# A change to a kernel

A Trainium2 kernel in Tile. Each change is traced through the code before it is run; then its result is given, and at the end why.

## The reference

~~~python
import numpy as np
import jax
import jax.numpy as jnp
def _softmax(x, axis=-1):
    return jax.nn.softmax(x, axis=axis)
def _gelu(x):
    return jax.nn.gelu(x, approximate=True)
def _silu(x):
    return jax.nn.silu(x)
def _sigmoid(x):
    return jax.nn.sigmoid(x)
def _layernorm(x, axis=-1, eps=1e-05):
    m = jnp.mean(x, axis=axis, keepdims=True)
    v = jnp.var(x, axis=axis, keepdims=True)
    return (x - m) / jnp.sqrt(v + eps)
def _scatter_add(tgt, idx, src, axis=0):
    return tgt.at[idx].add(src)
def _segment_sum(src, seg, n):
    return jax.ops.segment_sum(src, seg, n)
kernel_name = 'mk_adaln_ffn_d1_seqx_r2_eb3615'
def setup_inputs(seed: int=0):
    np.random.seed(seed)
    _w = jnp.asarray
    def _rec_inputs():
        import jax
        import jax.numpy as jnp
        _rk = jax.random.key(seed)
        x = -0.0003929 + 0.9999 * jax.random.normal(jax.random.fold_in(_rk, 1), (4, 1024, 512), jnp.float32)
        _lenS = 1024 - jax.random.randint(jax.random.fold_in(_rk, 7), (4,), 0, max(1, 1024 // 4) + 1, jnp.int32)
        _lenS2 = 1024 - jax.random.randint(jax.random.fold_in(_rk, 8), (4,), 0, max(1, 1024 // 4) + 1, jnp.int32)
        itok_B_0_63 = jax.random.randint(jax.random.fold_in(_rk, 11), (4,), 0, 64, jnp.int32)
        return (x, itok_B_0_63)
    x, itok_B_0_63 = _rec_inputs()
    def _L0_cond_setup():
        import jax, jax.numpy as jnp
        import numpy as np
        NUM_CATEGORIES = 64
        INPUT_DIM = 512
        HIDDEN_DIM = 512
        B = 128
        S = 64
        key = jax.random.key(seed)
        kx, kc, kw = jax.random.split(key, 3)
        x = jax.random.normal(kx, (B, S, INPUT_DIM), dtype=jnp.float32)
        cat_ids = jax.random.randint(kc, (B,), 0, NUM_CATEGORIES, dtype=jnp.int32)
        W = 0.02 * jax.random.normal(kw, (NUM_CATEGORIES, INPUT_DIM, HIDDEN_DIM), dtype=jnp.float32)
        b = jnp.zeros((NUM_CATEGORIES, HIDDEN_DIM), dtype=jnp.float32)
        return {'x': x, 'cat_ids': cat_ids, 'W': W, 'b': b}
    _L0_cond_all = _L0_cond_setup()
    _L0_cond_in = {k: v for k, v in _L0_cond_all.items() if k in ('W', 'b')}
    del _L0_cond_all
    def _L0_ffn_setup():
        import math
        import jax, jax.numpy as jnp
        import numpy as np
        B, S, D, F, E = (8, 1024, 512, 2048, 8)
        CAPACITY_FACTOR = 1.0
        key = jax.random.key(seed)
        k1, k2, k3, k4 = jax.random.split(key, 4)
        x = jax.random.normal(k1, (B, S, D), dtype=jnp.float32)
        Wr = jax.random.normal(k2, (D, E), dtype=jnp.float32) * (1.0 / math.sqrt(D))
        W1 = jax.random.normal(k3, (E, D, F), dtype=jnp.float32) * (1.0 / math.sqrt(D))
        W2 = jax.random.normal(k4, (E, F, D), dtype=jnp.float32) * (1.0 / math.sqrt(F))
        return {'x': x, 'Wr': Wr, 'W1': W1, 'W2': W2}
    _L0_ffn_all = _L0_ffn_setup()
    _L0_ffn_in = {k: v for k, v in _L0_ffn_all.items() if k in ('Wr', 'W1', 'W2')}
    del _L0_ffn_all
    return {'x': x, 'itok_B_0_63': itok_B_0_63, 'L0_cond_W': _L0_cond_in['W'], 'L0_cond_b': _L0_cond_in['b'], 'L0_ffn_Wr': _L0_ffn_in['Wr'], 'L0_ffn_W1': _L0_ffn_in['W1'], 'L0_ffn_W2': _L0_ffn_in['W2']}
def reference(x, itok_B_0_63, L0_cond_W, L0_cond_b, L0_ffn_Wr, L0_ffn_W1, L0_ffn_W2):
    import jax
    import jax.numpy as jnp
    def _L0_cond_ref(x, cat_ids, W, b):
        import jax, jax.numpy as jnp
        import numpy as np
        NUM_CATEGORIES = 64
        INPUT_DIM = 512
        HIDDEN_DIM = 512
        B = 128
        S = 64
        selected_W = W[cat_ids]
        selected_b = b[cat_ids]
        out = jnp.einsum('bsd,bdh->bsh', x, selected_W) + selected_b[:, None, :]
        return out
    def _L0_ffn_ref(x, Wr, W1, W2):
        import math
        import jax, jax.numpy as jnp
        import numpy as np
        B, S, D, F, E = (8, 1024, 512, 2048, 8)
        CAPACITY_FACTOR = 1.0
        b, s, d = x.shape
        t = b * s
        cap = max(math.ceil(t * CAPACITY_FACTOR / E), 1)
        xf = x.reshape(t, d)
        probs = jax.nn.softmax(xf.astype(jnp.float32) @ Wr, axis=-1)
        eidx = jnp.argmax(probs, axis=-1)
        p_tok = jnp.take_along_axis(probs, eidx[:, None], axis=1)[:, 0]
        onehot = jax.nn.one_hot(eidx, E, dtype=jnp.int32)
        rank_all = jnp.cumsum(onehot, axis=0) - onehot
        rank = jnp.take_along_axis(rank_all, eidx[:, None], axis=1)[:, 0]
        keep = rank < cap
        slot = jnp.where(keep, rank, cap)
        dispatch = jnp.zeros((E, cap + 1), dtype=jnp.int32).at[eidx, slot].set(jnp.arange(t, dtype=jnp.int32))
        valid = jnp.zeros((E, cap + 1), dtype=bool).at[eidx, slot].set(keep)
        dispatch = dispatch[:, :cap]
        valid = valid[:, :cap]
        xe = xf[dispatch]
        h = jnp.maximum(jnp.einsum('ecd,edf->ecf', xe, W1), 0.0)
        ye = jnp.einsum('ecf,efd->ecd', h, W2)
        pe = p_tok[dispatch]
        ye = ye * (pe * valid.astype(ye.dtype))[:, :, None]
        y = jnp.zeros((t, d), dtype=x.dtype).at[dispatch.reshape(-1)].add(ye.reshape(E * cap, d).astype(x.dtype))
        return y.reshape(b, s, d)
    x = x + _L0_ffn_ref(_L0_cond_ref(x, itok_B_0_63, L0_cond_W, L0_cond_b), L0_ffn_Wr, L0_ffn_W1, L0_ffn_W2)
    return x
_drawn_inputs = setup_inputs
def setup_inputs(seed=0):
    import zlib
    import numpy as np
    out = dict(_drawn_inputs(seed))
    spreads = {'L0_cond_b': (0.0, 0.1)}
    factors = {}
    for name, (base, spread) in spreads.items():
        noise = np.random.default_rng([zlib.crc32(name.encode()), seed]).standard_normal(out[name].shape)
        drawn = base * np.exp(spread * noise) if base else spread * noise
        out[name] = jnp.asarray(drawn.astype(out[name].dtype))
    for name, factor in factors.items():
        out[name] = (out[name] * factor).astype(out[name].dtype)
    return out
~~~

## The kernel

This version passes the check below.

~~~python
from contextlib import ExitStack
import concourse.bass as bass
import concourse.tile as tile
from concourse import mybir
from concourse.masks import make_identity, make_upper_triangular
from concourse._compat import with_exitstack
F32 = mybir.dt.float32
I32 = mybir.dt.int32
AF = mybir.ActivationFunctionType
ALU = mybir.AluOpType
AX = mybir.AxisListType
PSUM = bass.MemoryType.PSUM
DRAM = bass.MemoryType.DRAM
P = 128
FAR = 8192.0
@with_exitstack
def kernel_body(
    ctx: ExitStack,
    tc: tile.TileContext,
    x: bass.AP,
    cat: bass.AP,
    cond_w: bass.AP,
    cond_b: bass.AP,
    wr: bass.AP,
    w1: bass.AP,
    w2: bass.AP,
    out: bass.AP,
):
    nc = tc.nc
    B, S, D = x.shape
    NCAT = cond_w.shape[0]
    E, _, F = w1.shape
    T = B * S
    CAP = -(-T // E)
    KC = D // P
    NT = T // P
    GT = S // P
    XT = 4
    SC = CAP // P
    FB = 4
    NFB = F // (FB * P)
    NS = E * SC
    xf = x.rearrange("b s d -> (b s) d")
    of = out.rearrange("b s d -> (b s) d")
    const = ctx.enter_context(tc.tile_pool(name="const", bufs=1))
    dram = ctx.enter_context(tc.tile_pool(name="dram", bufs=1, space=DRAM))
    w1p = ctx.enter_context(tc.tile_pool(name="w1p", bufs=6))
    w2p = ctx.enter_context(tc.tile_pool(name="w2p", bufs=5))
    cat_sb = const.tile([1, B], I32, name="cat_sb")
    nc.sync.dma_start(out=cat_sb, in_=cat.unsqueeze(0))
    wr_sb = const.tile([P, KC, E], F32, name="wr_sb")
    nc.scalar.dma_start(out=wr_sb, in_=wr.rearrange("(kc p) e -> p kc e", p=P))
    ident = const.tile([P, P], F32, name="ident")
    make_identity(nc, ident)
    before = const.tile([P, P], F32, name="before")
    make_upper_triangular(nc, before, diag=False)
    ones = const.tile([P, P], F32, name="ones")
    nc.gpsimd.memset(ones, 1.0)
    def counted(name, shape, pattern, base=0, per_partition=0):
        whole = const.tile(shape, I32, name=f"{name}_i")
        nc.gpsimd.iota(whole, pattern=pattern, base=base, channel_multiplier=per_partition)
        real = const.tile(shape, F32, name=name)
        nc.vector.tensor_copy(real, whole)
        return real
    lane = counted("lane", [P, P], [[1, P]])
    tok = counted("tok", [P, NT], [[P, NT]], per_partition=1)
    first = counted("first", [P, E], [[-1, E]], base=E)
    steps = counted("steps", [P, SC + 1], [[P, SC + 1]])
    tok_far = const.tile([P, NT], F32, name="tok_far")
    nc.vector.tensor_scalar(tok_far, tok, FAR, None, ALU.add)
    carry = const.tile([P, E], F32, name="carry")
    nc.vector.memset(carry, 0.0)
    xc_dram = dram.tile([T, D], F32, name="xc_dram")
    table = const.tile([P, 3, NS], F32, name="table")
    src_row = const.tile([P, NS], I32, name="src_row")
    dst_row = const.tile([P, NS], I32, name="dst_row")
    weights = {}
    def load_weights(e, fb):
        a = w1p.tile([P, KC, FB * P], F32, tag="w1", name=f"w1_{e}_{fb}")
        nc.sync.dma_start(
            out=a,
            in_=w1[e, :, fb * FB * P : (fb + 1) * FB * P].rearrange("(kc p) f -> p kc f", p=P),
        )
        b = w2p.tile([P, FB, D], F32, tag="w2", name=f"w2_{e}_{fb}")
        nc.sync.dma_start(
            out=b,
            in_=w2[e, fb * FB * P : (fb + 1) * FB * P, :].rearrange("(fc p) d -> p fc d", p=P),
        )
        weights[e, fb] = (a, b)
    with (
        tc.tile_pool(name="cw", bufs=2) as cwp,
        tc.tile_pool(name="xin", bufs=5) as xin,
        tc.tile_pool(name="xco", bufs=2) as xco,
        tc.tile_pool(name="xt", bufs=3) as xtp,
        tc.tile_pool(name="rt", bufs=2) as rt,
        tc.tile_pool(name="lo", bufs=4) as lop,
        tc.tile_pool(name="ps_t", bufs=2, space=PSUM) as ps_t,
        tc.tile_pool(name="ps_x", bufs=2, space=PSUM) as ps_x,
        tc.tile_pool(name="ps_l", bufs=2, space=PSUM) as ps_l,
        tc.tile_pool(name="ps_r", bufs=1, space=PSUM) as ps_r,
        tc.tile_pool(name="ps_s", bufs=1, space=PSUM) as ps_s,
    ):
        slots = ps_s.tile([P, 3 * NS], F32, name="slots")
        cond, xrows, xT, xc, xcT, logits = {}, {}, {}, {}, {}, {}
        def load_batch(b):
            n = nc.sync.value_load(cat_sb[0:1, b : b + 1], min_val=0, max_val=NCAT - 1)
            w = cwp.tile([P, KC, D], F32, tag="cw", name=f"cw_{b}")
            nc.sync.dma_start(
                out=w,
                in_=cond_w[bass.ds(n, 1), :, :].rearrange("o (kc p) h -> p (o kc) h", p=P),
            )
            bias = cwp.tile([P, D], F32, tag="cb", name=f"cb_{b}")
            nc.sync.dma_start(
                out=bias, in_=cond_b[bass.ds(n, 1), :].to_broadcast([P, D])
            )
            cond[b] = (w, bias)
        def load_x(c):
            t = xin.tile([P, XT, D], F32, tag="x", name=f"x_{c}")
            nc.sync.dma_start(
                out=t,
                in_=xf[c * XT * P : (c + 1) * XT * P, :].rearrange("(j p) d -> p j d", p=P),
            )
            xrows[c] = t
        def transposed(i, src, tag):
            ps = ps_t.tile([P, KC, P], F32, tag="t", name=f"ps_{tag}_{i}")
            for kc in range(KC):
                nc.tensor.transpose(ps[:, kc, :], src[:, kc * P : (kc + 1) * P], ident)
            t = xtp.tile([P, KC, P], F32, tag=tag, name=f"{tag}_{i}")
            nc.scalar.copy(t, ps)
            return t
        def transpose_x(i):
            xT[i] = transposed(i, xrows[i // XT][:, i % XT, :], "xT")
        def linear(i):
            w, bias = cond[i // GT]
            ps = ps_x.tile([P, D], F32, tag="xc", name=f"ps_xc_{i}")
            t = xT.pop(i)
            for kc in range(KC):
                nc.tensor.matmul(
                    ps, lhsT=t[:, kc, :], rhs=w[:, kc, :], start=(kc == 0), stop=(kc == KC - 1)
                )
            c = i // XT
            if i % XT == 0:
                xc[c] = xco.tile([P, XT, D], F32, tag="xc", name=f"xc_{c}")
            nc.vector.tensor_tensor(xc[c][:, i % XT, :], ps, bias, ALU.add)
            if i % XT == XT - 1:
                nc.scalar.dma_start(
                    out=xc_dram[c * XT * P : (c + 1) * XT * P, :].rearrange(
                        "(j p) d -> p j d", p=P
                    ),
                    in_=xc[c],
                )
        def transpose_xc(i):
            xcT[i] = transposed(i, xc[i // XT][:, i % XT, :], "xcT")
        def router(i):
            g, j = divmod(i, GT)
            if j == 0:
                logits[g] = ps_l.tile([P, GT, E], F32, tag="lg", name=f"lg_{g}")
            t = xcT.pop(i)
            for kc in range(KC):
                nc.tensor.matmul(
                    logits[g][:, j, :],
                    lhsT=t[:, kc, :],
                    rhs=wr_sb[:, kc, :],
                    start=(kc == 0),
                    stop=(kc == KC - 1),
                )
        def over_experts(ap):
            return ap.unsqueeze(2).to_broadcast([P, GT, E])
        routed = {}
        def choose(g):
            lg = logits.pop(g)
            top = rt.tile([P, GT], F32, tag="top", name=f"top_{g}")
            nc.vector.tensor_reduce(top, lg, AX.X, ALU.max)
            won = rt.tile([P, GT, E], F32, tag="won", name=f"won_{g}")
            nc.vector.tensor_tensor(won, lg, over_experts(top), ALU.is_equal)
            nc.vector.tensor_tensor(
                won, won, first.unsqueeze(1).to_broadcast([P, GT, E]), ALU.mult
            )
            best = rt.tile([P, GT], F32, tag="best", name=f"best_{g}")
            nc.vector.tensor_reduce(best, won, AX.X, ALU.max)
            hot = rt.tile([P, GT, E], F32, tag="hot", name=f"hot_{g}")
            nc.vector.tensor_tensor(hot, won, over_experts(best), ALU.is_equal)
            ex = rt.tile([P, GT, E], F32, tag="ex", name=f"ex_{g}")
            nc.vector.tensor_tensor(ex, lg, over_experts(top), ALU.subtract)
            nc.scalar.activation(ex, ex, AF.Exp)
            total = rt.tile([P, GT], F32, tag="total", name=f"total_{g}")
            nc.vector.tensor_reduce(total, ex, AX.X, ALU.add)
            prob = rt.tile([P, GT], F32, tag="prob", name=f"prob_{g}")
            nc.vector.reciprocal(prob, total)
            past = rt.tile([P, GT, E], F32, tag="past", name=f"past_{g}")
            nc.vector.tensor_copy(past[:, 0, :], carry)
            for j in range(1, GT):
                nc.vector.tensor_tensor(
                    past[:, j, :], past[:, j - 1, :], hot[:, j - 1, :], ALU.add
                )
            nc.vector.tensor_tensor(carry, past[:, GT - 1, :], hot[:, GT - 1, :], ALU.add)
            routed[g] = (hot, prob, past)
        def rank(g):
            hot, prob, past = routed[g]
            rk = ps_r.tile([P, GT, E], F32, tag="rk", name=f"rk_{g}")
            nc.tensor.matmul(rk, lhsT=before, rhs=hot, start=True, stop=False)
            nc.tensor.matmul(rk, lhsT=ones, rhs=past, start=False, stop=True)
            own = rt.tile([P, GT, E], F32, tag="own", name=f"own_{g}")
            nc.vector.tensor_tensor(own, rk, hot, ALU.mult)
            r = rt.tile([P, GT], F32, tag="r", name=f"r_{g}")
            nc.vector.tensor_reduce(r, own, AX.X, ALU.add)
            ge = rt.tile([P, GT, SC + 1], F32, tag="ge", name=f"ge_{g}")
            nc.vector.tensor_tensor(
                ge,
                r.unsqueeze(2).to_broadcast([P, GT, SC + 1]),
                steps.unsqueeze(1).to_broadcast([P, GT, SC + 1]),
                ALU.is_ge,
            )
            blk = rt.tile([P, GT], F32, tag="blk", name=f"blk_{g}")
            nc.vector.tensor_reduce(blk, ge[:, :, 1:SC], AX.X, ALU.add)
            lo = rt.tile([P, GT], F32, tag="lo", name=f"lo_{g}")
            nc.vector.scalar_tensor_tensor(lo, blk, -float(P), r, ALU.mult, ALU.add)
            at = rt.tile([P, GT, SC], F32, tag="at", name=f"at_{g}")
            nc.vector.tensor_tensor(at, ge[:, :, 0:SC], ge[:, :, 1 : SC + 1], ALU.subtract)
            put = rt.tile([P, GT, 3, NS], F32, tag="put", name=f"put_{g}")
            for e in range(E):
                nc.vector.tensor_tensor(
                    put[:, :, 0, e * SC : (e + 1) * SC],
                    at,
                    hot[:, :, e : e + 1].to_broadcast([P, GT, SC]),
                    ALU.mult,
                )
            for k, value in ((1, tok[:, g * GT : (g + 1) * GT]), (2, prob)):
                nc.vector.tensor_tensor(
                    put[:, :, k, :],
                    put[:, :, 0, :],
                    value.unsqueeze(2).to_broadcast([P, GT, NS]),
                    ALU.mult,
                )
            left = rt.tile([P, GT], I32, tag="left", name=f"left_{g}")
            short = rt.tile([P, GT], F32, tag="short", name=f"short_{g}")
            nc.vector.tensor_copy(short, ge[:, :, SC])
            nc.vector.scalar_tensor_tensor(
                left, short, -FAR, tok_far[:, g * GT : (g + 1) * GT], ALU.mult, ALU.add
            )
            for j in range(GT):
                i = g * GT + j
                nc.gpsimd.indirect_dma_start(
                    out=of,
                    out_offset=bass.IndirectOffsetOnAxis(ap=left[:, j : j + 1], axis=0),
                    in_=xrows[i // XT][:, i % XT, :],
                    in_offset=None,
                    bounds_check=T - 1,
                    oob_is_err=False,
                )
            routed[g] = (lo, put)
        def fill(g):
            lo, put = routed.pop(g)
            for j in range(GT):
                i = g * GT + j
                at = lop.tile([P, P], F32, tag="lane_of", name=f"lane_of_{i}")
                nc.vector.tensor_scalar(at, lane, lo[:, j : j + 1], None, ALU.is_equal)
                nc.tensor.matmul(
                    slots,
                    lhsT=at,
                    rhs=put[:, j, :, :].rearrange("p k n -> p (k n)"),
                    start=(i == 0),
                    stop=(i == NT - 1),
                )
        load_batch(0)
        load_x(0)
        load_x(1)
        later = []
        for i in range(NT + 8):
            if i < NT and i % XT == 0:
                c = i // XT + 2
                if c < NT // XT:
                    if (c * XT) % GT == 0:
                        load_batch(c * XT // GT)
                    load_x(c)
                if 2 <= i // XT < 2 + NFB:
                    load_weights(0, i // XT - 2)
            if i < NT:
                transpose_x(i)
            if 0 <= i - 1 < NT:
                linear(i - 1)
            if 0 <= i - 2 < NT:
                transpose_xc(i - 2)
            if 0 <= i - 3 < NT:
                router(i - 3)
                if (i - 3) % GT == GT - 1:
                    g = (i - 3) // GT
                    choose(g)
                    later += [(i + 2, rank, g), (i + 4, fill, g)]
            for due, f, g in later:
                if due == i:
                    f(g)
        nc.vector.tensor_copy(table.rearrange("p k n -> p (k n)"), slots)
        nc.vector.tensor_copy(src_row, table[:, 1, :])
        far = rt.tile([P, NS], F32, tag="far", name="far")
        nc.vector.tensor_scalar(far, table[:, 1, :], FAR, None, ALU.add)
        nc.vector.scalar_tensor_tensor(dst_row, table[:, 0, :], -FAR, far, ALU.mult, ALU.add)
    xg = ctx.enter_context(tc.tile_pool(name="xg", bufs=SC))
    xr = ctx.enter_context(tc.tile_pool(name="xr", bufs=2 * SC))
    xep = ctx.enter_context(tc.tile_pool(name="xep", bufs=2))
    hp = ctx.enter_context(tc.tile_pool(name="hp", bufs=2))
    yp = ctx.enter_context(tc.tile_pool(name="yp", bufs=4))
    ps_e = ctx.enter_context(tc.tile_pool(name="ps_e", bufs=1, space=PSUM))
    ps_h = ctx.enter_context(tc.tile_pool(name="ps_h", bufs=3, space=PSUM))
    ps_y = ctx.enter_context(tc.tile_pool(name="ps_y", bufs=1, space=PSUM))
    rows, residual, xeT = {}, {}, {}
    def gather(e):
        for c in range(SC):
            n = e * SC + c
            for pool, source, into in ((xg, xc_dram, rows), (xr, xf, residual)):
                t = pool.tile([P, D], F32, tag="rows", name=f"rows_{n}")
                nc.gpsimd.indirect_dma_start(
                    out=t,
                    out_offset=None,
                    in_=source,
                    in_offset=bass.IndirectOffsetOnAxis(ap=src_row[:, n : n + 1], axis=0),
                )
                into[n] = t
    def transpose_rows(e):
        t = xep.tile([P, KC, CAP], F32, tag="xeT", name=f"xeT_{e}")
        for c in range(SC):
            r = rows.pop(e * SC + c)
            ps = ps_e.tile([P, KC, P], F32, tag="t", name=f"ps_e_{e}_{c}")
            for kc in range(KC):
                nc.tensor.transpose(ps[:, kc, :], r[:, kc * P : (kc + 1) * P], ident)
            nc.vector.tensor_copy(t[:, :, c * P : (c + 1) * P], ps)
        xeT[e] = t
    gather(0)
    transpose_rows(0)
    for e in range(E):
        if e + 1 < E:
            gather(e + 1)
        ys = [ps_y.tile([P, D], F32, tag=f"y{c}", name=f"y_{e}_{c}") for c in range(SC)]
        for fb in range(NFB):
            if e + 1 < E:
                load_weights(e + 1, fb)
            a, b = weights.pop((e, fb))
            h = hp.tile([P, FB, CAP], F32, tag="h", name=f"h_{e}_{fb}")
            for fc in range(FB):
                ps = ps_h.tile([P, CAP], F32, tag="h", name=f"ps_h_{e}_{fb}_{fc}")
                for kc in range(KC):
                    nc.tensor.matmul(
                        ps,
                        lhsT=a[:, kc, fc * P : (fc + 1) * P],
                        rhs=xeT[e][:, kc, :],
                        start=(kc == 0),
                        stop=(kc == KC - 1),
                    )
                nc.scalar.activation(h[:, fc, :], ps, AF.Relu)
            if fb == NFB - 1 and e + 1 < E:
                transpose_rows(e + 1)
            for fc in range(FB):
                for c in range(SC):
                    nc.tensor.matmul(
                        ys[c],
                        lhsT=h[:, fc, c * P : (c + 1) * P],
                        rhs=b[:, fc, :],
                        start=(fb == 0 and fc == 0),
                        stop=(fb == NFB - 1 and fc == FB - 1),
                    )
        for c in range(SC):
            n = e * SC + c
            y = yp.tile([P, D], F32, tag="y", name=f"yo_{e}_{c}")
            nc.vector.scalar_tensor_tensor(
                y, ys[c], table[:, 2, n : n + 1], residual.pop(n), ALU.mult, ALU.add
            )
            nc.gpsimd.indirect_dma_start(
                out=of,
                out_offset=bass.IndirectOffsetOnAxis(ap=dst_row[:, n : n + 1], axis=0),
                in_=y,
                in_offset=None,
                bounds_check=T - 1,
                oob_is_err=False,
            )
_INS = ["x", "itok_B_0_63", "L0_cond_W", "L0_cond_b", "L0_ffn_Wr", "L0_ffn_W1", "L0_ffn_W2"]
_OUTS = [((4, 1024, 512), "float32")]
def kernel(**inputs):
    import numpy as _np
    import concourse.bacc as _bacc
    import concourse.tile as _tile
    from concourse import mybir as _mybir
    from concourse.bass_utils import run_bass_kernel_spmd as _run
    nc = _bacc.Bacc("TRN2", target_bir_lowering=False, num_devices=1)
    arrays, args = {}, []
    for name in _INS:
        a = _np.ascontiguousarray(inputs[name])
        arrays[f"in_{name}_dram"] = a
        args.append(
            nc.dram_tensor(
                f"in_{name}_dram", a.shape, _mybir.dt.from_np(a.dtype), kind="ExternalInput"
            ).ap()
        )
    for i, (shape, dtype) in enumerate(_OUTS):
        dt = _mybir.dt.from_np(_np.dtype(dtype))
        args.append(nc.dram_tensor(f"out_{i}_dram", shape, dt, kind="ExternalOutput").ap())
    with _tile.TileContext(nc) as tc:
        kernel_body(tc, *args)
    r = _run(nc, [arrays], core_ids=[0])
    return r.results[0]["out_0_dram"]
~~~

## The check

Each version is built for the chip and then run in the instruction-level simulator with its race detector on. The run must end, and the outputs must be finite and agree with the reference within bounds. A version can fail by a data race, a semaphore race, a deadlock, NaN or inf, wrong values, a read of memory that it has not written, or a refusal by the build. The simulator fills memory that was never written with NaN and refuses most reads of bytes that still belong to an earlier tile. Tile gives a tile its slot at its first write; tiles of one tag take their slots in the order in which the code first writes them, while other ready work may be reordered; a deadlock over slots is found when the kernel is built. The race detector takes semaphore waits and drains, with what follows from them, as order. Queue order serves between TensorE's matmuls and transposes, except in the row-tile case below; on another engine it does not order a compute instruction's write after an earlier compute instruction's read, whatever the distance. It also counts as data races, when nothing orders them, two engines on one PSUM bank and 32-partition quadrant, reads included; two matmuls from different row tiles of one tiling mode into one bank and quadrant; and two Pool instructions in which different Q7 cores both read or both write the same 16 partitions, the cores being counted from each operand's start partition. A wait on an engine's compute instruction covers its earlier compute instructions. Most reads of SBUF or PSUM bytes last written under another tensor's name are refused, padding included.

## Change 1, to the kernel above

~~~diff
--- before.py
+++ after.py
@@ -5,6 +5,7 @@
 from concourse.masks import make_identity, make_upper_triangular
 from concourse._compat import with_exitstack
 F32 = mybir.dt.float32
+BF16 = mybir.dt.bfloat16
 I32 = mybir.dt.int32
 AF = mybir.ActivationFunctionType
 ALU = mybir.AluOpType
@@ -36,22 +37,30 @@
     NT = T // P
     GT = S // P
     XT = 4
+    CT = XT * P
+    CB = GT // XT
     SC = CAP // P
     FB = 4
     NFB = F // (FB * P)
     NS = E * SC
+    Q = 32
+    PC, TC = D, D + 1
+    ROW = D + 2
     xf = x.rearrange("b s d -> (b s) d")
     of = out.rearrange("b s d -> (b s) d")
     const = ctx.enter_context(tc.tile_pool(name="const", bufs=1))
     dram = ctx.enter_context(tc.tile_pool(name="dram", bufs=1, space=DRAM))
-    w1p = ctx.enter_context(tc.tile_pool(name="w1p", bufs=6))
-    w2p = ctx.enter_context(tc.tile_pool(name="w2p", bufs=5))
+    w1p = ctx.enter_context(tc.tile_pool(name="w1p", bufs=3))
+    w2p = ctx.enter_context(tc.tile_pool(name="w2p", bufs=4))
+    def unordered(group, ins):
+        tc.declare_no_dep(ins.ins, group=group, reason="distinct rows")
+        tc.add_to_no_dep_group(group, ins.ins)
     cat_sb = const.tile([1, B], I32, name="cat_sb")
     nc.sync.dma_start(out=cat_sb, in_=cat.unsqueeze(0))
-    wr_sb = const.tile([P, KC, E], F32, name="wr_sb")
-    nc.scalar.dma_start(out=wr_sb, in_=wr.rearrange("(kc p) e -> p kc e", p=P))
     ident = const.tile([P, P], F32, name="ident")
     make_identity(nc, ident)
+    zeros = const.tile([P, ROW], F32, name="zeros")
+    nc.gpsimd.memset(zeros, 0.0)
     before = const.tile([P, P], F32, name="before")
     make_upper_triangular(nc, before, diag=False)
     ones = const.tile([P, P], F32, name="ones")
@@ -62,18 +71,11 @@
         real = const.tile(shape, F32, name=name)
         nc.vector.tensor_copy(real, whole)
         return real
-    lane = counted("lane", [P, P], [[1, P]])
-    tok = counted("tok", [P, NT], [[P, NT]], per_partition=1)
+    near = counted("near", [P, NT], [[P, NT]], base=-int(FAR), per_partition=1)
     first = counted("first", [P, E], [[-1, E]], base=E)
-    steps = counted("steps", [P, SC + 1], [[P, SC + 1]])
-    tok_far = const.tile([P, NT], F32, name="tok_far")
-    nc.vector.tensor_scalar(tok_far, tok, FAR, None, ALU.add)
     carry = const.tile([P, E], F32, name="carry")
     nc.vector.memset(carry, 0.0)
-    xc_dram = dram.tile([T, D], F32, name="xc_dram")
-    table = const.tile([P, 3, NS], F32, name="table")
-    src_row = const.tile([P, NS], I32, name="src_row")
-    dst_row = const.tile([P, NS], I32, name="dst_row")
+    slots = dram.tile([T, ROW], F32, name="slots")
     weights = {}
     def load_weights(e, fb):
         a = w1p.tile([P, KC, FB * P], F32, tag="w1", name=f"w1_{e}_{fb}")
@@ -89,19 +91,17 @@
         weights[e, fb] = (a, b)
     with (
         tc.tile_pool(name="cw", bufs=2) as cwp,
-        tc.tile_pool(name="xin", bufs=5) as xin,
-        tc.tile_pool(name="xco", bufs=2) as xco,
+        tc.tile_pool(name="rows", bufs=4) as rowp,
         tc.tile_pool(name="xt", bufs=3) as xtp,
+        tc.tile_pool(name="wrp", bufs=1) as wrp,
+        tc.tile_pool(name="junk", bufs=1) as junkp,
         tc.tile_pool(name="rt", bufs=2) as rt,
-        tc.tile_pool(name="lo", bufs=4) as lop,
         tc.tile_pool(name="ps_t", bufs=2, space=PSUM) as ps_t,
-        tc.tile_pool(name="ps_x", bufs=2, space=PSUM) as ps_x,
-        tc.tile_pool(name="ps_l", bufs=2, space=PSUM) as ps_l,
+        tc.tile_pool(name="ps_x", bufs=3, space=PSUM) as ps_x,
+        tc.tile_pool(name="ps_l", bufs=1, space=PSUM) as ps_l,
         tc.tile_pool(name="ps_r", bufs=1, space=PSUM) as ps_r,
-        tc.tile_pool(name="ps_s", bufs=1, space=PSUM) as ps_s,
     ):
-        slots = ps_s.tile([P, 3 * NS], F32, name="slots")
-        cond, xrows, xT, xc, xcT, logits = {}, {}, {}, {}, {}, {}
+        cond, xin, rows, xT, wrc, routed = {}, {}, {}, {}, {}, {}
         def load_batch(b):
             n = nc.sync.value_load(cat_sb[0:1, b : b + 1], min_val=0, max_val=NCAT - 1)
             w = cwp.tile([P, KC, D], F32, tag="cw", name=f"cw_{b}")
@@ -115,223 +115,281 @@
             )
             cond[b] = (w, bias)
         def load_x(c):
-            t = xin.tile([P, XT, D], F32, tag="x", name=f"x_{c}")
+            rows[c] = rowp.tile([P, XT, ROW], F32, tag="rows", name=f"rows_{c}")
+            t = rowp.tile([P, XT, D], F32, tag="x", name=f"x_{c}")
             nc.sync.dma_start(
                 out=t,
-                in_=xf[c * XT * P : (c + 1) * XT * P, :].rearrange("(j p) d -> p j d", p=P),
-            )
-            xrows[c] = t
-        def transposed(i, src, tag):
-            ps = ps_t.tile([P, KC, P], F32, tag="t", name=f"ps_{tag}_{i}")
-            for kc in range(KC):
-                nc.tensor.transpose(ps[:, kc, :], src[:, kc * P : (kc + 1) * P], ident)
-            t = xtp.tile([P, KC, P], F32, tag=tag, name=f"{tag}_{i}")
-            nc.scalar.copy(t, ps)
-            return t
-        def transpose_x(i):
-            xT[i] = transposed(i, xrows[i // XT][:, i % XT, :], "xT")
-        def linear(i):
-            w, bias = cond[i // GT]
-            ps = ps_x.tile([P, D], F32, tag="xc", name=f"ps_xc_{i}")
-            t = xT.pop(i)
+                in_=xf[c * CT : (c + 1) * CT, :].rearrange("(j p) d -> p j d", p=P),
+            )
+            xin[c] = t
+        def clear(k, n):
+            r = T // n
+            nc.scalar.dma_start(
+                out=slots[k * r : (k + 1) * r, :].rearrange("(j p) d -> p j d", p=P),
+                in_=zeros.unsqueeze(1).to_broadcast([P, r // P, ROW]),
+            )
+        wr_t = wrp.tile([P, E, D], F32, name="wr_t")
+        for k in range(2):
+            half = D // 2
+            raw = w2p.tile([P, FB, D], F32, tag="w2", name=f"wr_raw_{k}")
+            raw = raw.rearrange("p a d -> p (a d)")
+            nc.scalar.dma_start(
+                out=raw,
+                in_=wr[k * half : (k + 1) * half, :]
+                .rearrange("d e -> (d e)")
+                .unsqueeze(0)
+                .to_broadcast([P, half * E]),
+            )
+            put = (nc.scalar.copy, nc.gpsimd.tensor_copy)[k]
+            put(wr_t[:, :, k * half : (k + 1) * half], raw.rearrange("p (d e) -> p e d", e=E))
+        def through(b, part, parts):
+            if b not in wrc:
+                wrc[b] = wrp.tile([P, KC, Q], F32, name=f"wrc_{b}")
+                nc.vector.memset(wrc[b], 0.0)
+            w, _ = cond[b]
+            for e in range(part * E // parts, (part + 1) * E // parts):
+                if b == B - 1:
+                    prod = junkp.tile([P, KC, D], F32, tag="prod", name=f"prod_{b}_{e}")
+                    nc.gpsimd.tensor_tensor(
+                        prod, w, wr_t[:, e : e + 1, :].to_broadcast([P, KC, D]), ALU.mult
+                    )
+                for kc in range(KC):
+                    at = wrc[b][:, kc, e : e + 1]
+                    if b == B - 1:
+                        nc.scalar.activation(
+                            prod[:, kc, :], prod[:, kc, :], AF.Copy, accum_out=at
+                        )
+                    else:
+                        junk = junkp.tile([P, D], BF16, tag="junk", name=f"junk_{b}_{e}_{kc}")
+                        nc.vector.tensor_tensor_reduce(
+                            out=junk,
+                            in0=w[:, kc, :],
+                            in1=wr_t[:, e, :],
+                            op0=ALU.mult,
+                            op1=ALU.add,
+                            scale=1.0,
+                            scalar=0.0,
+                            accum_out=at,
+                        )
+        def transpose_x(c):
+            t = xtp.tile([P, KC, CT], F32, tag="xT", name=f"xT_{c}")
+            for j in range(XT):
+                ps = ps_t.tile([P, KC, P], F32, tag="t", name=f"ps_xT_{c}_{j}")
+                for kc in range(KC):
+                    nc.tensor.transpose(
+                        ps[:, kc, :], xin[c][:, j, kc * P : (kc + 1) * P], ident
+                    )
+                nc.scalar.copy(t[:, :, j * P : (j + 1) * P], ps)
+            xT[c] = t
+        def linear(c, j):
+            w, bias = cond[c // CB]
+            ps = ps_x.tile([P, D], F32, tag="xc", name=f"ps_xc_{c}_{j}")
             for kc in range(KC):
                 nc.tensor.matmul(
-                    ps, lhsT=t[:, kc, :], rhs=w[:, kc, :], start=(kc == 0), stop=(kc == KC - 1)
-                )
-            c = i // XT
-            if i % XT == 0:
-                xc[c] = xco.tile([P, XT, D], F32, tag="xc", name=f"xc_{c}")
-            nc.vector.tensor_tensor(xc[c][:, i % XT, :], ps, bias, ALU.add)
-            if i % XT == XT - 1:
-                nc.scalar.dma_start(
-                    out=xc_dram[c * XT * P : (c + 1) * XT * P, :].rearrange(
-                        "(j p) d -> p j d", p=P
-                    ),
-                    in_=xc[c],
-                )
-        def transpose_xc(i):
-            xcT[i] = transposed(i, xc[i // XT][:, i % XT, :], "xcT")
-        def router(i):
-            g, j = divmod(i, GT)
-            if j == 0:
-                logits[g] = ps_l.tile([P, GT, E], F32, tag="lg", name=f"lg_{g}")
-            t = xcT.pop(i)
-            for kc in range(KC):
-                nc.tensor.matmul(
-                    logits[g][:, j, :],
-                    lhsT=t[:, kc, :],
-                    rhs=wr_sb[:, kc, :],
+                    ps,
+                    lhsT=xT[c][:, kc, j * P : (j + 1) * P],
+                    rhs=w[:, kc, :],
                     start=(kc == 0),
                     stop=(kc == KC - 1),
                 )
+            nc.vector.tensor_tensor(rows[c][:, j, 0:D], ps, bias, ALU.add)
+        def router(b):
+            lg = rt.tile([P, GT, E], F32, tag="lg", name=f"lg_{b}")
+            for k in range(CB):
+                c = b * CB + k
+                ps = ps_l.tile([P, CT], F32, tag="lT", name=f"ps_lT_{c}")
+                for kc in range(KC):
+                    nc.tensor.matmul(
+                        ps[kc * Q : (kc + 1) * Q, :],
+                        lhsT=wrc[b][:, kc, :],
+                        rhs=xT[c][:, kc, :],
+                        start=True,
+                        stop=True,
+                    )
+                part = rt.tile([P, CT], F32, tag="part", name=f"part_{c}")
+                nc.scalar.copy(part, ps)
+                ps = ps_l.tile([P, XT, P], F32, tag="l", name=f"ps_l_{c}")
+                for j in range(XT):
+                    nc.tensor.transpose(ps[:, j, :], part[:, j * P : (j + 1) * P], ident)
+                nc.vector.tensor_reduce(
+                    lg[:, k * XT : (k + 1) * XT, :],
+                    ps.rearrange("p j (g q) -> p j q g", q=Q)[:, :, 0:E, :],
+                    AX.X,
+                    ALU.add,
+                )
+            return lg
         def over_experts(ap):
             return ap.unsqueeze(2).to_broadcast([P, GT, E])
-        routed = {}
-        def choose(g):
-            lg = logits.pop(g)
-            top = rt.tile([P, GT], F32, tag="top", name=f"top_{g}")
+        def bias_logits(b):
+            off = rt.tile([P, E], F32, tag="off", name=f"off_{b}")
+            _, bias = cond[b]
+            for k in range(0, E, KC):
+                prod = junkp.tile([P, KC, D], F32, tag="prod", name=f"prodb_{b}_{k}")
+                nc.gpsimd.tensor_tensor(
+                    prod, wr_t[:, k : k + KC, :], bias.unsqueeze(1).to_broadcast([P, KC, D]), ALU.mult
+                )
+                for e in range(k, k + KC):
+                    nc.scalar.activation(
+                        prod[:, e - k, :], prod[:, e - k, :], AF.Copy, accum_out=off[:, e : e + 1]
+                    )
+            return off
+        def choose(b, lg, off):
+            nc.vector.tensor_tensor(
+                lg, lg, off.unsqueeze(1).to_broadcast([P, GT, E]), ALU.add
+            )
+            top = rt.tile([P, GT], F32, tag="top", name=f"top_{b}")
             nc.vector.tensor_reduce(top, lg, AX.X, ALU.max)
-            won = rt.tile([P, GT, E], F32, tag="won", name=f"won_{g}")
+            won = rt.tile([P, GT, E], F32, tag="won", name=f"won_{b}")
             nc.vector.tensor_tensor(won, lg, over_experts(top), ALU.is_equal)
             nc.vector.tensor_tensor(
                 won, won, first.unsqueeze(1).to_broadcast([P, GT, E]), ALU.mult
             )
-            best = rt.tile([P, GT], F32, tag="best", name=f"best_{g}")
+            best = rt.tile([P, GT], F32, tag="best", name=f"best_{b}")
             nc.vector.tensor_reduce(best, won, AX.X, ALU.max)
-            hot = rt.tile([P, GT, E], F32, tag="hot", name=f"hot_{g}")
+            hot = rt.tile([P, GT, E], F32, tag="hot", name=f"hot_{b}")
             nc.vector.tensor_tensor(hot, won, over_experts(best), ALU.is_equal)
-            ex = rt.tile([P, GT, E], F32, tag="ex", name=f"ex_{g}")
-            nc.vector.tensor_tensor(ex, lg, over_experts(top), ALU.subtract)
-            nc.scalar.activation(ex, ex, AF.Exp)
-            total = rt.tile([P, GT], F32, tag="total", name=f"total_{g}")
-            nc.vector.tensor_reduce(total, ex, AX.X, ALU.add)
-            prob = rt.tile([P, GT], F32, tag="prob", name=f"prob_{g}")
-            nc.vector.reciprocal(prob, total)
-            past = rt.tile([P, GT, E], F32, tag="past", name=f"past_{g}")
+            past = rt.tile([P, GT, E], F32, tag="past", name=f"past_{b}")
             nc.vector.tensor_copy(past[:, 0, :], carry)
             for j in range(1, GT):
                 nc.vector.tensor_tensor(
                     past[:, j, :], past[:, j - 1, :], hot[:, j - 1, :], ALU.add
                 )
             nc.vector.tensor_tensor(carry, past[:, GT - 1, :], hot[:, GT - 1, :], ALU.add)
-            routed[g] = (hot, prob, past)
-        def rank(g):
-            hot, prob, past = routed[g]
-            rk = ps_r.tile([P, GT, E], F32, tag="rk", name=f"rk_{g}")
+            ex = rt.tile([P, GT, E], F32, tag="ex", name=f"ex_{b}")
+            nc.vector.tensor_tensor(ex, lg, over_experts(top), ALU.subtract)
+            nc.scalar.activation(ex, ex, AF.Exp)
+            total = rt.tile([P, GT], F32, tag="total", name=f"total_{b}")
+            nc.vector.tensor_reduce(total, ex, AX.X, ALU.add)
+            prob = rt.tile([P, GT], F32, tag="prob", name=f"prob_{b}")
+            nc.vector.reciprocal(prob, total)
+            routed[b] = (hot, past, best, prob)
+        def rank(b):
+            hot, past, best, prob = routed.pop(b)
+            rk = ps_r.tile([P, GT, E], F32, tag="rk", name=f"rk_{b}")
             nc.tensor.matmul(rk, lhsT=before, rhs=hot, start=True, stop=False)
             nc.tensor.matmul(rk, lhsT=ones, rhs=past, start=False, stop=True)
-            own = rt.tile([P, GT, E], F32, tag="own", name=f"own_{g}")
+            own = rt.tile([P, GT, E], F32, tag="own", name=f"own_{b}")
             nc.vector.tensor_tensor(own, rk, hot, ALU.mult)
-            r = rt.tile([P, GT], F32, tag="r", name=f"r_{g}")
+            r = rt.tile([P, GT], F32, tag="r", name=f"r_{b}")
             nc.vector.tensor_reduce(r, own, AX.X, ALU.add)
-            ge = rt.tile([P, GT, SC + 1], F32, tag="ge", name=f"ge_{g}")
-            nc.vector.tensor_tensor(
-                ge,
-                r.unsqueeze(2).to_broadcast([P, GT, SC + 1]),
-                steps.unsqueeze(1).to_broadcast([P, GT, SC + 1]),
-                ALU.is_ge,
-            )
-            blk = rt.tile([P, GT], F32, tag="blk", name=f"blk_{g}")
-            nc.vector.tensor_reduce(blk, ge[:, :, 1:SC], AX.X, ALU.add)
-            lo = rt.tile([P, GT], F32, tag="lo", name=f"lo_{g}")
-            nc.vector.scalar_tensor_tensor(lo, blk, -float(P), r, ALU.mult, ALU.add)
-            at = rt.tile([P, GT, SC], F32, tag="at", name=f"at_{g}")
-            nc.vector.tensor_tensor(at, ge[:, :, 0:SC], ge[:, :, 1 : SC + 1], ALU.subtract)
-            put = rt.tile([P, GT, 3, NS], F32, tag="put", name=f"put_{g}")
-            for e in range(E):
-                nc.vector.tensor_tensor(
-                    put[:, :, 0, e * SC : (e + 1) * SC],
-                    at,
-                    hot[:, :, e : e + 1].to_broadcast([P, GT, SC]),
-                    ALU.mult,
+            over = rt.tile([P, GT], F32, tag="over", name=f"over_{b}")
+            nc.vector.tensor_scalar(over, r, float(CAP), FAR, ALU.is_ge, ALU.mult)
+            at = rt.tile([P, GT], F32, tag="at", name=f"at_{b}")
+            nc.vector.scalar_tensor_tensor(at, best, -float(CAP), r, ALU.mult, ALU.add)
+            dest = rt.tile([P, GT], I32, tag="dest", name=f"dest_{b}")
+            nc.vector.scalar_tensor_tensor(dest, at, float(E * CAP), over, ALU.add, ALU.add)
+            for k in range(CB):
+                c = b * CB + k
+                span = slice(k * XT, (k + 1) * XT)
+                nc.gpsimd.tensor_copy(rows[c][:, :, PC : PC + 1], prob[:, span].unsqueeze(2))
+                nc.gpsimd.tensor_copy(
+                    rows[c][:, :, TC : TC + 1], near[:, c * XT : (c + 1) * XT].unsqueeze(2)
                 )
-            for k, value in ((1, tok[:, g * GT : (g + 1) * GT]), (2, prob)):
-                nc.vector.tensor_tensor(
-                    put[:, :, k, :],
-                    put[:, :, 0, :],
-                    value.unsqueeze(2).to_broadcast([P, GT, NS]),
-                    ALU.mult,
-                )
-            left = rt.tile([P, GT], I32, tag="left", name=f"left_{g}")
-            short = rt.tile([P, GT], F32, tag="short", name=f"short_{g}")
-            nc.vector.tensor_copy(short, ge[:, :, SC])
-            nc.vector.scalar_tensor_tensor(
-                left, short, -FAR, tok_far[:, g * GT : (g + 1) * GT], ALU.mult, ALU.add
-            )
-            for j in range(GT):
-                i = g * GT + j
+            routed[b] = dest
+        def scatter(c, j):
+            dest = routed[c // CB]
+            k = (c % CB) * XT + j
+            unordered(
+                "slots",
                 nc.gpsimd.indirect_dma_start(
-                    out=of,
-                    out_offset=bass.IndirectOffsetOnAxis(ap=left[:, j : j + 1], axis=0),
-                    in_=xrows[i // XT][:, i % XT, :],
+                    out=slots,
+                    out_offset=bass.IndirectOffsetOnAxis(ap=dest[:, k : k + 1], axis=0),
+                    in_=rows[c][:, j, :],
                     in_offset=None,
                     bounds_check=T - 1,
                     oob_is_err=False,
-                )
-            routed[g] = (lo, put)
-        def fill(g):
-            lo, put = routed.pop(g)
-            for j in range(GT):
-                i = g * GT + j
-                at = lop.tile([P, P], F32, tag="lane_of", name=f"lane_of_{i}")
-                nc.vector.tensor_scalar(at, lane, lo[:, j : j + 1], None, ALU.is_equal)
-                nc.tensor.matmul(
-                    slots,
-                    lhsT=at,
-                    rhs=put[:, j, :, :].rearrange("p k n -> p (k n)"),
-                    start=(i == 0),
-                    stop=(i == NT - 1),
-                )
-        load_batch(0)
-        load_x(0)
-        load_x(1)
-        later = []
-        for i in range(NT + 8):
-            if i < NT and i % XT == 0:
-                c = i // XT + 2
-                if c < NT // XT:
-                    if (c * XT) % GT == 0:
-                        load_batch(c * XT // GT)
-                    load_x(c)
-                if 2 <= i // XT < 2 + NFB:
-                    load_weights(0, i // XT - 2)
-            if i < NT:
-                transpose_x(i)
-            if 0 <= i - 1 < NT:
-                linear(i - 1)
-            if 0 <= i - 2 < NT:
-                transpose_xc(i - 2)
-            if 0 <= i - 3 < NT:
-                router(i - 3)
-                if (i - 3) % GT == GT - 1:
-                    g = (i - 3) // GT
-                    choose(g)
-                    later += [(i + 2, rank, g), (i + 4, fill, g)]
-            for due, f, g in later:
-                if due == i:
-                    f(g)
-        nc.vector.tensor_copy(table.rearrange("p k n -> p (k n)"), slots)
-        nc.vector.tensor_copy(src_row, table[:, 1, :])
-        far = rt.tile([P, NS], F32, tag="far", name="far")
-        nc.vector.tensor_scalar(far, table[:, 1, :], FAR, None, ALU.add)
-        nc.vector.scalar_tensor_tensor(dst_row, table[:, 0, :], -FAR, far, ALU.mult, ALU.add)
-    xg = ctx.enter_context(tc.tile_pool(name="xg", bufs=SC))
-    xr = ctx.enter_context(tc.tile_pool(name="xr", bufs=2 * SC))
+                ),
+            )
+        def fetch(b):
+            load_batch(b)
+            for k in range(CB):
+                load_x(b * CB + k)
+        def route(b):
+            off = bias_logits(b)
+            lg = router(b)
+            choose(b, lg, off)
+        fetch(0)
+        fetch(1)
+        for b in range(B):
+            if b == 0:
+                through(0, 0, 1)
+            for k in range(CB):
+                transpose_x(b * CB + k)
+            if b == 0:
+                for k in range(4):
+                    clear(k, 4)
+            if b == B - 1:
+                route(b)
+            for i in range(GT):
+                c, j = b * CB + i // XT, i % XT
+                linear(c, j)
+                if b + 1 < B:
+                    through(b + 1, i, GT)
+                if b == B - 1:
+                    if i == 1:
+                        rank(b)
+                    if i >= 2:
+                        scatter(b * CB + (i - 2) // XT, (i - 2) % XT)
+            if b < B - 1:
+                route(b)
+                rank(b)
+                for i in range(GT):
+                    scatter(b * CB + i // XT, i % XT)
+                if b + 2 < B:
+                    fetch(b + 2)
+                if b < 2:
+                    load_weights(0, 2 * b)
+                    load_weights(0, 2 * b + 1)
+            else:
+                for i in range(GT - 2, GT):
+                    scatter(b * CB + i // XT, i % XT)
+    xg = ctx.enter_context(tc.tile_pool(name="xg", bufs=2))
     xep = ctx.enter_context(tc.tile_pool(name="xep", bufs=2))
     hp = ctx.enter_context(tc.tile_pool(name="hp", bufs=2))
     yp = ctx.enter_context(tc.tile_pool(name="yp", bufs=4))
     ps_e = ctx.enter_context(tc.tile_pool(name="ps_e", bufs=1, space=PSUM))
     ps_h = ctx.enter_context(tc.tile_pool(name="ps_h", bufs=3, space=PSUM))
     ps_y = ctx.enter_context(tc.tile_pool(name="ps_y", bufs=1, space=PSUM))
-    rows, residual, xeT = {}, {}, {}
-    def gather(e):
+    mine, xeT = {}, {}
+    def fetch_rows(e):
+        t = xg.tile([P, SC, ROW], F32, tag="own", name=f"own_{e}")
+        nc.sync.dma_start(
+            out=t,
+            in_=slots[e * CAP : (e + 1) * CAP, :].rearrange("(c p) r -> p c r", p=P),
+        )
+        dst = xg.tile([P, SC], I32, tag="dst", name=f"dst_{e}")
+        token = t[:, :, TC : TC + 1].rearrange("p c o -> p (c o)")
+        nc.vector.tensor_scalar(dst, token, FAR, None, ALU.add)
+        src = xg.tile([P, SC], I32, tag="src", name=f"src_{e}")
+        nc.vector.tensor_scalar(src, token, FAR, float(T - 1), ALU.add, ALU.min)
+        keep = xg.tile([P, SC, D], F32, tag="keep", name=f"keep_{e}")
         for c in range(SC):
-            n = e * SC + c
-            for pool, source, into in ((xg, xc_dram, rows), (xr, xf, residual)):
-                t = pool.tile([P, D], F32, tag="rows", name=f"rows_{n}")
-                nc.gpsimd.indirect_dma_start(
-                    out=t,
-                    out_offset=None,
-                    in_=source,
-                    in_offset=bass.IndirectOffsetOnAxis(ap=src_row[:, n : n + 1], axis=0),
-                )
-                into[n] = t
+            nc.gpsimd.indirect_dma_start(
+                out=keep[:, c, :],
+                out_offset=None,
+                in_=xf,
+                in_offset=bass.IndirectOffsetOnAxis(ap=src[:, c : c + 1], axis=0),
+            )
+        mine[e] = (t, dst, keep)
     def transpose_rows(e):
         t = xep.tile([P, KC, CAP], F32, tag="xeT", name=f"xeT_{e}")
+        r = mine[e][0]
         for c in range(SC):
-            r = rows.pop(e * SC + c)
             ps = ps_e.tile([P, KC, P], F32, tag="t", name=f"ps_e_{e}_{c}")
             for kc in range(KC):
-                nc.tensor.transpose(ps[:, kc, :], r[:, kc * P : (kc + 1) * P], ident)
+                nc.tensor.transpose(ps[:, kc, :], r[:, c, kc * P : (kc + 1) * P], ident)
             nc.vector.tensor_copy(t[:, :, c * P : (c + 1) * P], ps)
         xeT[e] = t
-    gather(0)
+    fetch_rows(0)
     transpose_rows(0)
     for e in range(E):
         if e + 1 < E:
-            gather(e + 1)
+            fetch_rows(e + 1)
         ys = [ps_y.tile([P, D], F32, tag=f"y{c}", name=f"y_{e}_{c}") for c in range(SC)]
         for fb in range(NFB):
+            if e == 0:
+                q = slice(fb * T // NFB, (fb + 1) * T // NFB)
+                nc.scalar.dma_start(out=of[q, :], in_=xf[q, :])
             if e + 1 < E:
                 load_weights(e + 1, fb)
             a, b = weights.pop((e, fb))
@@ -358,19 +416,22 @@
                         start=(fb == 0 and fc == 0),
                         stop=(fb == NFB - 1 and fc == FB - 1),
                     )
+        r, dst, keep = mine.pop(e)
         for c in range(SC):
-            n = e * SC + c
             y = yp.tile([P, D], F32, tag="y", name=f"yo_{e}_{c}")
             nc.vector.scalar_tensor_tensor(
-                y, ys[c], table[:, 2, n : n + 1], residual.pop(n), ALU.mult, ALU.add
-            )
-            nc.gpsimd.indirect_dma_start(
-                out=of,
-                out_offset=bass.IndirectOffsetOnAxis(ap=dst_row[:, n : n + 1], axis=0),
-                in_=y,
-                in_offset=None,
-                bounds_check=T - 1,
-                oob_is_err=False,
+                y, ys[c], r[:, c, PC : PC + 1], keep[:, c, :], ALU.mult, ALU.add
+            )
+            unordered(
+                "out",
+                nc.gpsimd.indirect_dma_start(
+                    out=of,
+                    out_offset=bass.IndirectOffsetOnAxis(ap=dst[:, c : c + 1], axis=0),
+                    in_=y,
+                    in_offset=None,
+                    bounds_check=T - 1,
+                    oob_is_err=False,
+                ),
             )
 _INS = ["x", "itok_B_0_63", "L0_cond_W", "L0_cond_b", "L0_ffn_Wr", "L0_ffn_W1", "L0_ffn_W2"]
 _OUTS = [((4, 1024, 512), "float32")]
~~~

### Trace

1. Hunks in order.
 - Constants: `BF16`, `CT`=512, `CB`=2, `Q`=32, `PC`=512, `TC`=513, `ROW`=514.
 - Pools `w1p` 6→3 and `w2p` 5→4; new helper `unordered`.
 - `wr_sb`, `lane`, `tok`, `steps`, `table`, `src_row`, `dst_row` and `xc_dram` go; `zeros`, `near` and DRAM `slots` [4096,514] come.
 - Phase 1: pools `rows`, `wrp`, `junk`; PSUM `ps_t` 2, `ps_x` 3, `ps_l` tags `lT` and `l`, `ps_r` 1.
 - Routing: `through` forms W·Wr per batch, `router` multiplies it by xT in column tiles, `bias_logits` adds b·Wr, `rank` yields `dest`, `scatter` sends rows into `slots`.
 - Phase 2: `fetch_rows` with a plain load plus a residual gather; copy of `xf` to `of`; grouped scatter into `of`.

2. PSUM count. Phase 1: 2 + 3 + 2 + 1 = 8 banks; `lT` is 512 fp32 and `l` is 4×128 fp32, one bank each. Phase 2: 1 + 3 + 4 = 8. Both fit exactly.

3. SBUF, bytes per partition, phase 1.
 - const: 3×512 + 2056 (2080 padded) + 2×128 + about 130 ≈ 4000.
 - `w1p` 3×8192 = 24576; `w2p` 4×8192 = 32768; `cw`/`cb` 2×(8192+2048) = 20480.
 - `rows` 4×8224 = 32896 and `x` 4×8192 = 32768; `xT` 3×8192 = 24576.
 - `wr_t` 16384 plus four `wrc` of 512 = 18432. Default tags must follow names, since `counted` keeps several `real` tiles alive in a one-buffer pool.
 - `junk` 8192 + 1024 = 9216; `rt` 2×(6×256 + 2048 + 10×32) = 7808.
 - Sum ≈ 207520, against about 208 KiB = 212992. It fits with about 5.3 KiB left. Phase 2 is about 61.3 K + 33 K + 16.4 K + 16.4 K + 8.2 K, far below.

4. Weights of the router. `raw` is 4×512 = 2048 = 256×8 elements, filled by a broadcast DMA; `put` rearranges it to `p e d`, ScalarE for half 0 and GpSimd for half 1, so `wr_t` is fully written. `wrc[b]` gets a memset, then columns 0..7 by `accum_out`; columns 8..31 stay zero. `junk` is bf16, but the accumulator `at` is fp32 and VectorE computes in fp32, so the discarded output does not limit the sum. For batch 3, GpSimd writes `prod` (SBUF only, legal) and ScalarE reduces it in place.

5. Does `off`, which has no memset, get read before being written? `accum_out=off[:, e : e + 1]` runs for k=0 (e 0..3) and k=4 (e 4..7), covering all eight. As an output the accumulator is written there; `choose` reads it later. This closes unless `accum_out` reads its target, which nothing printed indicates.

6. Column tiles. `ps[kc * Q : (kc + 1) * Q, :]` starts at 0, 32, 64, 96 with M=32 and K=128. Does a `start=True` for kc=1 clear kc=0? The Trainium skill's PSUM page has the zero region as the bank times the quadrants written, so each group owns its quadrant. Row tile is the full array for all four, so the different-row-tile rule is not met. All 128 partitions are written, `part` is full, and the transposes give 128 columns (g,q). The reduction view `p j q g` limited to q<8 sums g, giving four partial sums over kc as logits [P,4,8]. Correct.

7. Ranks. `best` = 8−e, so `dest` = r − 512·best + 4096 + over = 512e + r, with 8192 added for r ≥ 512; the bounds check 4095 drops those. For e=7, r=511: 4095. Values are exact in fp32. `carry`, `past` and the two `rk` matmuls stay as before.

8. Empty slots. `zeros` clears four blocks of 1024 rows. Filled rows hold token−8192 at `TC`; adding 8192 restores the token. An empty row gives 8192: `dst` is dropped, `src` is clamped to 4095, probability 0. Overflow tokens get x from `of[q, :]` ← `xf[q, :]`, four quarters covering 4096 rows. Finite everywhere.

9. Row contents. `scatter` reads 514 columns: 0..511 from `linear`, 512 and 513 from GpSimd copies in `rank`. In batch 3, `rank` at i=1 writes `rows_7` before `linear(7,0)`; `rows_6` was written at i=0, so tag order holds. `rows_7` takes the slot of `rows_3`, freed by batch 1's scatters. At i=2 `scatter(6,0)` follows `linear(6,0)`; the last two are issued after the loop. All 32 row blocks are scattered once.

10. Slots over `cw`: batch 2 is fetched after batch 0's `linear`, `bias_logits` and `through`, with two buffers. `through(b+1)` always finds `cond[b+1]`: fetches 0 and 1 up front, 2 at the end of b=0, 3 at the end of b=1. `xT` has three slots and two users per batch. `prod` has one slot, used in sequence. Closed.

11. Weight slots: `load_weights(0, 3)` is the fourth `w1` tile in three slots. It needs `w1_0_0` released, which needs the first FFN matmuls, which need `fetch_rows(0)`, issued later on the same `nc.sync`. Is that a cycle? It would be if the blocked DMA held its place in the queue. Slots are granted at the first write while other ready work may pass, so the load has no slot and `fetch_rows(0)`, of another tag, goes ahead. Then fb=0 frees `w1_0_0`, `w1_0_3` loads, `w1_1_0` takes `w1_0_1`'s slot after fb=1, and so on in tag order. `w2`: raw0, raw1, w2_0_0, w2_0_1 fill four slots, w2_0_2 and w2_0_3 reuse the raws. No tile waits on a later tile of its own tag. No cycle.

12. Order on `slots` and `out`. `unordered` removes dependence only among members of one group. Clears and the `of` copies are outside it, so scatters still depend on them, and `fetch_rows` on the scatters. Within a group, destinations differ: each (e, r) is unique and each token occupies one slot; dropped indices write nothing. The Trainium skill says DMAs have no order without a semaphore, but distinct rows need none. Whether the reader is tied to every member of the group lies in the builder and is not printed.

13. Operand forms. `token` merges (c o) with o of size 1 and c step 514; a size-one axis adds no stride, so the view is one step of 514, although the grouping code is not shown. `r[:, c, PC : PC + 1]` is a [P,1] scalar. VectorE inputs all start at partition 0, and each takes at most one PSUM tensor: `ps` with `bias`, `rk` with `hot`, `ys[c]` with `keep`. GpSimd touches no PSUM.

14. Numerics. Logits by x·(W·Wr)+b·Wr differ from the reference by fp32 rounding only; a flipped argmax among 4096 tokens with logits near 0.45 spread is unlikely.

15. Weighing: no certain fault appears. The residual risks are the grouped scatters, the size-one grouping and the tight SBUF total. The riskiest new access is the `slots` load in `fetch_rows`, closed by the clears and scatters being its dependences and by unique `dest` values. The forecast is a pass.

Verdict before the run: it passes the check (chance of passing: 74 in 100).

### Result

The version passed the check. It also gave the right result on a Trainium2 chip.

## Why change 1 passed

A near version produced NaN or inf:

~~~text
NonfiniteError: slots_92 has 1024 nan elements, 0.1949317738791423%
~~~

From that version to this one (the hunks that bear on the fault; 4 others are left out):

~~~diff
--- before.py
+++ after.py
@@ -45,6 +45,6 @@
     NS = E * SC
     Q = 32
-    PC, TC, XC = D, D + 1, D + 2
-    ROW = XC + D
+    PC, TC = D, D + 1
+    ROW = D + 2
     xf = x.rearrange("b s d -> (b s) d")
     of = out.rearrange("b s d -> (b s) d")
@@ -60,5 +60,5 @@
     ident = const.tile([P, P], F32, name="ident")
     make_identity(nc, ident)
-    zeros = const.tile([P, XC], F32, name="zeros")
+    zeros = const.tile([P, ROW], F32, name="zeros")
     nc.gpsimd.memset(zeros, 0.0)
     before = const.tile([P, P], F32, name="before")
@@ -116,20 +116,16 @@
             cond[b] = (w, bias)
         def load_x(c):
-            t = rowp.tile([P, XT, ROW], F32, tag="rows", name=f"rows_{c}")
+            rows[c] = rowp.tile([P, XT, ROW], F32, tag="rows", name=f"rows_{c}")
+            t = rowp.tile([P, XT, D], F32, tag="x", name=f"x_{c}")
             nc.sync.dma_start(
-                out=t[:, :, XC:ROW],
+                out=t,
                 in_=xf[c * CT : (c + 1) * CT, :].rearrange("(j p) d -> p j d", p=P),
             )
-            rows[c] = t
-        def keep_x(c):
-            nc.scalar.dma_start(
-                out=of[c * CT : (c + 1) * CT, :].rearrange("(j p) d -> p j d", p=P),
-                in_=rows[c][:, :, XC:ROW],
-            )
+            xin[c] = t
         def clear(k, n):
             r = T // n
             nc.scalar.dma_start(
-                out=slots[k * r : (k + 1) * r, 0:XC].rearrange("(j p) d -> p j d", p=P),
-                in_=zeros.unsqueeze(1).to_broadcast([P, r // P, XC]),
+                out=slots[k * r : (k + 1) * r, :].rearrange("(j p) d -> p j d", p=P),
+                in_=zeros.unsqueeze(1).to_broadcast([P, r // P, ROW]),
             )
         wr_t = wrp.tile([P, E, D], F32, name="wr_t")
@@ -365,11 +359,20 @@
         )
         dst = xg.tile([P, SC], I32, tag="dst", name=f"dst_{e}")
-        nc.vector.tensor_scalar(
-            dst, t[:, :, TC : TC + 1].rearrange("p c o -> p (c o)"), FAR, None, ALU.add
-        )
-        mine[e] = (t, dst)
+        token = t[:, :, TC : TC + 1].rearrange("p c o -> p (c o)")
+        nc.vector.tensor_scalar(dst, token, FAR, None, ALU.add)
+        src = xg.tile([P, SC], I32, tag="src", name=f"src_{e}")
+        nc.vector.tensor_scalar(src, token, FAR, float(T - 1), ALU.add, ALU.min)
+        keep = xg.tile([P, SC, D], F32, tag="keep", name=f"keep_{e}")
+        for c in range(SC):
+            nc.gpsimd.indirect_dma_start(
+                out=keep[:, c, :],
+                out_offset=None,
+                in_=xf,
+                in_offset=bass.IndirectOffsetOnAxis(ap=src[:, c : c + 1], axis=0),
+            )
+        mine[e] = (t, dst, keep)
     def transpose_rows(e):
         t = xep.tile([P, KC, CAP], F32, tag="xeT", name=f"xeT_{e}")
-        r, _ = mine[e]
+        r = mine[e][0]
         for c in range(SC):
             ps = ps_e.tile([P, KC, P], F32, tag="t", name=f"ps_e_{e}_{c}")
@@ -411,9 +417,9 @@
                         stop=(fb == NFB - 1 and fc == FB - 1),
                     )
-        r, dst = mine.pop(e)
+        r, dst, keep = mine.pop(e)
         for c in range(SC):
             y = yp.tile([P, D], F32, tag="y", name=f"yo_{e}_{c}")
             nc.vector.scalar_tensor_tensor(
-                y, ys[c], r[:, c, PC : PC + 1], r[:, c, XC:ROW], ALU.mult, ALU.add
+                y, ys[c], r[:, c, PC : PC + 1], keep[:, c, :], ALU.mult, ALU.add
             )
             unordered(
~~~

`fetch_rows` loads all 512 rows of an expert, but an expert chosen by fewer than 512 tokens leaves rows that no `scatter` writes. The deciding rule comes from the check: memory never written holds NaN.

What holds here is `out=slots[k * r : (k + 1) * r, :]` fed from `zeros` of `[P, ROW]`. Four clears of 1024 rows cover all 514 columns of 4096 rows. An empty row gives x 0, probability 0 and token 0, so `dst` is 8192 and is dropped, while `src` is clamped to 4095 and gathers a real `xf` row.

The near version had `ROW = XC + D`, 1026 columns, but cleared only `0:XC`, 514 of them. Its residual, columns `XC:ROW`, was written only by scatters. The message fits: 1024 over 0.1949317738791423% is 525312 elements, which is 512 × 1026, one expert's block, and 1024 NaN is 2 × 512, two empty rows' residual. Likely the load in `fetch_rows` met it, as the message names only `slots_92`. The passing version takes the residual from `xf` into `keep` and clears the whole row.

The trace in hindsight. The forecast was right, and step 8 decided it: the clears of four blocks of 1024 rows, the dropped index 8192 and the clamp to 4095. It did not say that the clears cover all 514 columns, which is where the near version failed. Step 15 ranks the same load as riskiest.

Step 3 is false in "10×32": `rt` has nine 32-byte tags (`off`, `top`, `best`, `total`, `prob`, `r`, `over`, `at`, `dest`), so `rt` takes 7744 bytes and the sum is 207456, leaving about 5400. The fit stands.

Steps 5, 11, 12 and 13 leaned on unprinted builder behaviour: `accum_out`, the ungranted weight load, the grouped scatters and the size-one grouping. The pass settles them for the check, as no deadlock, race or refusal appeared. The correct result on the chip was reported as well. For the inputs run, any flipped argmax of step 14 stayed within the check's bounds.

To carry over. When scattered rows are later loaded as a full fixed-capacity block, check that the clear covers every column the load reads, because rows no index reaches keep only what the clear wrote.
